# Filler matmuls on the tensor engine between the aggregation matmuls of the main block loop

A Trainium2 kernel in raw Bass, reviewed for correctness before it was run.

## The reference

~~~python
import numpy as np
import jax
import jax.numpy as jnp
def _softmax(x, axis=-1):
    return jax.nn.softmax(x, axis=axis)
def _gelu(x):
    return jax.nn.gelu(x, approximate=True)
def _silu(x):
    return jax.nn.silu(x)
def _sigmoid(x):
    return jax.nn.sigmoid(x)
def _layernorm(x, axis=-1, eps=1e-05):
    m = jnp.mean(x, axis=axis, keepdims=True)
    v = jnp.var(x, axis=axis, keepdims=True)
    return (x - m) / jnp.sqrt(v + eps)
def _scatter_add(tgt, idx, src, axis=0):
    return tgt.at[idx].add(src)
def _segment_sum(src, seg, n):
    return jax.ops.segment_sum(src, seg, n)
kernel_name = 'mk_gnn_ffn_d1_gnn_r8_68f33d'
def setup_inputs(seed: int=0):
    np.random.seed(seed)
    _w = jnp.asarray
    def _rec_inputs():
        import jax
        import jax.numpy as jnp
        _gk = jax.random.key(seed)
        x = -0.0003713 + 1 * jax.random.normal(jax.random.fold_in(_gk, 1), (6250, 256), jnp.float32)
        _s = jax.random.randint(jax.random.fold_in(_gk, 2), (50000,), 0, 6250, jnp.int32)
        _d = jax.random.randint(jax.random.fold_in(_gk, 3), (50000,), 0, 6250, jnp.int32)
        _loop = jnp.arange(6250, dtype=jnp.int32)
        src = jnp.concatenate([_s, _d, _loop])
        dst = jnp.concatenate([_d, _s, _loop])
        _o = jnp.argsort(dst, stable=True)
        src = src[_o]
        dst = dst[_o]
        edge_weight = jax.random.uniform(jax.random.fold_in(_gk, 12), (106250,), jnp.float32, 0.0, 0.999998)
        return (x, src, dst, edge_weight)
    x, src, dst, edge_weight = _rec_inputs()
    def _L0_gnn_setup():
        import jax, jax.numpy as jnp
        import numpy as np
        N = 6250
        E = 100000
        F_IN = 256
        F_OUT = 256
        key = jax.random.key(seed)
        k1, k2, k3, k4, k5, k6 = jax.random.split(key, 6)
        x = jax.random.normal(k1, (N, F_IN), dtype=jnp.float32)
        edge_index = jax.random.randint(k2, (2, E), 0, N, dtype=jnp.int64)
        edge_values = jax.random.uniform(k3, (E,), dtype=jnp.float32)
        s_w = float(np.sqrt(6.0 / (F_IN + F_OUT)))
        s_a = float(np.sqrt(6.0 / (F_OUT + 1)))
        W = jax.random.uniform(k4, (F_IN, F_OUT), dtype=jnp.float32, minval=-s_w, maxval=s_w)
        a1 = jax.random.uniform(k5, (F_OUT, 1), dtype=jnp.float32, minval=-s_a, maxval=s_a)
        a2 = jax.random.uniform(k6, (F_OUT, 1), dtype=jnp.float32, minval=-s_a, maxval=s_a)
        return {'x': x, 'edge_index': edge_index, 'edge_values': edge_values, 'W': W, 'a1': a1, 'a2': a2}
    _L0_gnn_all = _L0_gnn_setup()
    _L0_gnn_in = {k: v for k, v in _L0_gnn_all.items() if k in ('W', 'a1', 'a2')}
    del _L0_gnn_all
    def _L0_ffn_setup():
        import jax, jax.numpy as jnp
        import numpy as np
        DIM = 256
        H = 8
        D = 64
        G = 64
        INNER = H * D
        SCALE = D ** (-0.5)
        key = jax.random.key(seed)
        ks = jax.random.split(key, 12)
        B, N = (4, 2048)
        x = jax.random.normal(ks[0], (B, N, DIM), dtype=jnp.float32)
        s = lambda fan_in: 1.0 / np.sqrt(fan_in)
        W_fx = jax.random.normal(ks[1], (DIM, INNER), dtype=jnp.float32) * s(DIM)
        b_fx = jnp.zeros((INNER,), dtype=jnp.float32)
        W_x = jax.random.normal(ks[2], (DIM, INNER), dtype=jnp.float32) * s(DIM)
        b_x = jnp.zeros((INNER,), dtype=jnp.float32)
        A = jax.random.normal(ks[3], (G, D), dtype=jnp.float32)
        Q, _ = jnp.linalg.qr(A.T)
        W_slice = Q[:, :G].astype(jnp.float32)
        b_slice = jnp.zeros((G,), dtype=jnp.float32)
        W_q = jax.random.normal(ks[4], (D, D), dtype=jnp.float32) * s(D)
        W_k = jax.random.normal(ks[5], (D, D), dtype=jnp.float32) * s(D)
        W_v = jax.random.normal(ks[6], (D, D), dtype=jnp.float32) * s(D)
        W_out = jax.random.normal(ks[7], (INNER, DIM), dtype=jnp.float32) * s(INNER)
        b_out = jnp.zeros((DIM,), dtype=jnp.float32)
        temperature = jnp.ones((1, H, 1, 1), dtype=jnp.float32) * 0.5
        return {'x': x, 'W_fx': W_fx, 'b_fx': b_fx, 'W_x': W_x, 'b_x': b_x, 'W_slice': W_slice, 'b_slice': b_slice, 'W_q': W_q, 'W_k': W_k, 'W_v': W_v, 'W_out': W_out, 'b_out': b_out, 'temperature': temperature}
    _L0_ffn_all = _L0_ffn_setup()
    _L0_ffn_in = {k: v for k, v in _L0_ffn_all.items() if k in ('W_fx', 'b_fx', 'W_x', 'b_x', 'W_slice', 'b_slice', 'W_q', 'W_k', 'W_v', 'W_out', 'b_out', 'temperature')}
    del _L0_ffn_all
    return {'x': x, 'src': src, 'dst': dst, 'edge_weight': edge_weight, 'L0_gnn_W': _L0_gnn_in['W'], 'L0_gnn_a1': _L0_gnn_in['a1'], 'L0_gnn_a2': _L0_gnn_in['a2'], 'L0_ffn_W_fx': _L0_ffn_in['W_fx'], 'L0_ffn_b_fx': _L0_ffn_in['b_fx'], 'L0_ffn_W_x': _L0_ffn_in['W_x'], 'L0_ffn_b_x': _L0_ffn_in['b_x'], 'L0_ffn_W_slice': _L0_ffn_in['W_slice'], 'L0_ffn_b_slice': _L0_ffn_in['b_slice'], 'L0_ffn_W_q': _L0_ffn_in['W_q'], 'L0_ffn_W_k': _L0_ffn_in['W_k'], 'L0_ffn_W_v': _L0_ffn_in['W_v'], 'L0_ffn_W_out': _L0_ffn_in['W_out'], 'L0_ffn_b_out': _L0_ffn_in['b_out'], 'L0_ffn_temperature': _L0_ffn_in['temperature']}
def reference(x, src, dst, edge_weight, L0_gnn_W, L0_gnn_a1, L0_gnn_a2, L0_ffn_W_fx, L0_ffn_b_fx, L0_ffn_W_x, L0_ffn_b_x, L0_ffn_W_slice, L0_ffn_b_slice, L0_ffn_W_q, L0_ffn_W_k, L0_ffn_W_v, L0_ffn_W_out, L0_ffn_b_out, L0_ffn_temperature):
    import jax
    import jax.numpy as jnp
    def _L0_gnn_ref(x, edge_index, edge_values, W, a1, a2):
        import jax, jax.numpy as jnp
        import numpy as np
        N = 6250
        E = 100000
        F_IN = 256
        F_OUT = 256
        n = x.shape[0]
        row, col = (edge_index[0], edge_index[1])
        support = x @ W
        r_D = jax.nn.sigmoid(support @ a2)
        gated = r_D * support
        msg = gated[col] * edge_values[:, None]
        out = jax.ops.segment_sum(msg, row, num_segments=n)
        sumnorm = jax.ops.segment_sum(edge_values * r_D[col, 0], row, num_segments=n)
        out = out / sumnorm[:, None]
        l_D = jax.nn.softplus(out @ a1)
        out = jnp.maximum(out, 0.0) + l_D * jnp.minimum(out, 0.0)
        out = jax.nn.elu(out)
        return out
    def _L0_ffn_ref(x, W_fx, b_fx, W_x, b_x, W_slice, b_slice, W_q, W_k, W_v, W_out, b_out, temperature):
        import jax, jax.numpy as jnp
        import numpy as np
        DIM = 256
        H = 8
        D = 64
        G = 64
        INNER = H * D
        SCALE = D ** (-0.5)
        B, N, _ = x.shape
        fx_mid = (x @ W_fx + b_fx).reshape(B, N, H, D).transpose(0, 2, 1, 3)
        x_mid = (x @ W_x + b_x).reshape(B, N, H, D).transpose(0, 2, 1, 3)
        temp = jnp.clip(temperature, 0.1, 5.0)
        slice_weights = jax.nn.softmax((x_mid @ W_slice + b_slice) / temp, axis=-1)
        slice_norm = slice_weights.sum(axis=2)
        slice_token = jnp.einsum('bhnc,bhng->bhgc', fx_mid, slice_weights)
        slice_token = slice_token / (slice_norm[..., None] + 1e-05)
        q = slice_token @ W_q
        k = slice_token @ W_k
        v = slice_token @ W_v
        attn = jax.nn.softmax(jnp.einsum('bhgc,bhkc->bhgk', q, k) * SCALE, axis=-1)
        out_slice = jnp.einsum('bhgk,bhkc->bhgc', attn, v)
        out_x = jnp.einsum('bhgc,bhng->bhnc', out_slice, slice_weights)
        out_x = out_x.transpose(0, 2, 1, 3).reshape(B, N, INNER)
        return out_x @ W_out + b_out
    edge_index = jnp.stack([src, dst])
    x = x + _L0_gnn_ref(_layernorm(x, axis=-1), edge_index, edge_weight, L0_gnn_W, L0_gnn_a1, L0_gnn_a2)
    x = x + _L0_ffn_ref(_layernorm(x, axis=-1)[None], L0_ffn_W_fx, L0_ffn_b_fx, L0_ffn_W_x, L0_ffn_b_x, L0_ffn_W_slice, L0_ffn_b_slice, L0_ffn_W_q, L0_ffn_W_k, L0_ffn_W_v, L0_ffn_W_out, L0_ffn_b_out, L0_ffn_temperature)[0]
    return x
_drawn_inputs = setup_inputs
def setup_inputs(seed=0):
    import zlib
    import numpy as np
    out = dict(_drawn_inputs(seed))
    spreads = {'L0_ffn_b_fx': (0.0, 0.1),
     'L0_ffn_b_x': (0.0, 0.8),
     'L0_ffn_b_slice': (0.0, 2.0),
     'L0_ffn_b_out': (0.0, 0.1),
     'L0_ffn_temperature': (0.5, 0.6)}
    factors = {'L0_ffn_W_x': 8.0, 'L0_ffn_W_slice': 8.0, 'L0_ffn_W_q': 8.0, 'L0_ffn_W_k': 8.0}
    for name, (base, spread) in spreads.items():
        noise = np.random.default_rng([zlib.crc32(name.encode()), seed]).standard_normal(out[name].shape)
        drawn = base * np.exp(spread * noise) if base else spread * noise
        out[name] = jnp.asarray(drawn.astype(out[name].dtype))
    for name, factor in factors.items():
        out[name] = (out[name] * factor).astype(out[name].dtype)
    return out
~~~

## The kernel before

This version passed the check below.

Parts that the change does not touch are left out, as marked.

~~~python
import numpy as np
from contextlib import ExitStack
import concourse.bass as bass
from concourse import mybir
F32 = mybir.dt.float32
BF16 = mybir.dt.bfloat16
I32 = mybir.dt.int32
U8 = mybir.dt.uint8
ALU = mybir.AluOpType
ACT = mybir.ActivationFunctionType
AX = mybir.AxisListType
P = 128
N = 6250
F = 256
E = 106250
NB = -(-N // P)
TAIL = N - (NB - 1) * P
ECOL = E // P
EREST = E - ECOL * P
EC = -(-(ECOL + 1) // 32) * 32
TQ = 18
TS = TQ - 1
T = NB * TQ
OV = -(-(E // P + NB) // 2) * 2
PB = TQ * P + P
LL = NB * PB + OV * P + (EC - ECOL) * P
GC = 32
HC = GC // 2
RUN = 80
NG = EC // GC
HS = HC + 1
VB = 2 * NB
G0 = 2
assert NG % 2 == 0 and (NG - G0) * 2 == NB - 1
UG = (5, 10, 15, TQ)
BF = 5
AH = 9
H = 8
G = 64
D = 64
HG = H * G
NP2 = H // 2
GW = F + 1
U = 8
Q = 7
assert NB % Q == 0
EPS = 1e-5
SCALE = float(D) ** -0.5
# ... lines 49 to 62 left out
def build(nc, x, src, dst, ew, W, a1, a2, W_fx, b_fx, W_x, b_x, W_slice, b_slice, W_q, W_k, W_v,
          W_out, b_out, temp, out, gtab, srt, ovs):
    with ExitStack() as ctx:
        def sb(name, shape, dt=F32):
            return ctx.enter_context(nc.sbuf_tensor(name, shape, dt))
        def sem(name):
            return ctx.enter_context(nc.semaphore(name))
        bank = [ctx.enter_context(nc.psum_tensor(f"bank{i}", [P, 512], F32)) for i in range(8)]
# ... lines 71 to 75 left out
        RW = max(TQ * GW, 4736)
        SW = max(TQ * P, 2308)
# ... lines 78 to 80 left out
        S = S_t[:, 0:TQ * P].rearrange("p (u r) -> p u r", r=P)
        class Carve:
            def __init__(self, t, at, end):
                self.t, self.at, self.end = t, at, end
            def __call__(self, n, dt=F32):
                v = self.t[:, self.at:self.at + n]
                self.at += n
                assert self.at <= self.end
                return v if dt == F32 else v.bitcast(dt)
        carve = Carve(big, NB * GW, 4 * NB * P)
        rowi = carve(EC, I32)
# ... lines 92 to 167 left out
        iotap = sb("iotap", [P, 1])
        ident = sb("ident", [P, P])
        ones = sb("ones", [P, P])
        valid = sb("valid", [P, NB])
# ... lines 172 to 191 left out
        RI, ZD, ZA, EX, LG, LD, VA, LV, RS, NW, NM = range(11)
# ... lines 193 to 339 left out
        LAST = NB - 1
# ... lines 341 to 420 left out
        def _(pool):
# ... lines 422 to 433 left out
            def send(g, k, h):
                if isinstance(g, int) and g == 0 and h == 0:
                    pool.wait_ge(s_zdma, 32)
                else:
                    pool.wait_ge(s_run, g * 32 + h * 16)
                pool.wait_ge(s_idx0, g + (1 + h))
# ... lines 440 to 455 left out
            def scatter(i, k, start=False):
                for n, t in enumerate((packf, ewf)):
                    if n == 1 or not start:
                        pool.wait_ge(s_scat[k], i * 32 * U + n * 16 * U)
                    if n == 1:
                        pool.sem_inc(s_tick, 1)
                        pool.tensor_scalar(ring_s[:, k, :], ring_s[:, k, :], LL, None, ALU.add)
                    else:
                        pool.tensor_copy(ring_s[:, k, :], sloti[:, ds((i * 2 + k) * U, U)])
                    pool.tensor_copy(ring_r[:, k, :], t[:, ds((i * 2 + k) * U, U)]).then_inc(s_stage, 1)
# ... lines 466 to 516 left out
        def _(dve):
# ... lines 518 to 530 left out
            dve.wait_ge(s_const, 8)
            v.tensor_scalar(ident[:, :], iota[:, :], iotap[:, 0:1], None, ALU.is_equal)
            v.tensor_scalar(lower, iota[:, :], iotap[:, 0:1], None, ALU.is_gt)
            v.tensor_scalar(lowerb, iota[:, :], iotap[:, 0:1], None, ALU.is_gt)
# ... lines 535 to 667 left out
            def both(g, k, i, last=False):
                if i is None:
                    place(g - 1, 1 - k)
                rank(g, k, None if last else g + 1, None if i is None else i - 1)
            both(G0, 0, None)
            both(G0 + 1, 1, 1)
# ... lines 674 to 824 left out
            def softmax(b, start=False):
# ... lines 826 to 834 left out
                v.tensor_tensor(heads(sw[:, :]), heads(lg[:, :]),
                                hm[:, 2, :].unsqueeze(2).broadcast_to([P, H, G]), ALU.mult).then_inc(s_sw, 1)
            def main(b, k, left, start=False):
                if left >= 1:
                    select(b + 1, 1 - k, AH, TQ)
                take(b, k, left == 0)
                if left >= 2:
                    decode(b + 2, k)
                gnn(b)
                if left >= 2:
                    select(b + 2, k, 0, AH)
                if left == 0:
                    v.memset(W3[:, :, :], 0.0).then_inc(s_w3z, 1)
                softmax(b, start)
# ... lines 849 to 999 left out
            xtrans(LAST, 0, False)
            gate(LAST, 0, False)
            gated(LAST, 0)
            def main(b, start=False):
                act.wait_ge(s_z1, b + 1)
                a.activation(col(EX), col(ZA), ACT.Exp).then_inc(s_l1, 1)
                act.wait_ge(s_l1, b * 2 + 1)
                a.activation(col(LG), col(EX), ACT.Ln, bias=1.0).then_inc(s_l1, 1)
                if not start:
                    act.wait_ge(s_x1, b)
                a.activation(pos[:, :], ag[:, 0:F], ACT.Relu, scale=col(RI)).then_inc(s_rel, 1)
                act.wait_ge(s_l2, b + 1)
                a.activation(neg[:, :], neg[:, :], ACT.Exp, scale=col(LD)).then_inc(s_ex, 1)
                step.n = 1
                step.loop = b
                guess(b + 2, col(RS), col(LV), col(VA))
                act.wait_ge(s_rs, b + 2)
                if not start:
                    act.wait_ge(s_M, b)
                a.activation(xn[:, :], res[:, ds(b, 1), :].rearrange("p o f -> p (o f)"), ACT.Identity,
                             bias=col(NM), scale=col(RS)).then_inc(s_xn, 1)
                if not start:
                    keep(b - 1)
                act.wait_ge(s_xt, b + NB + 1)
                if not start:
                    act.wait_ge(s_lm, b)
                a.copy(xT[:, :], bank[6][:, 0:F]).then_inc(s_xc, 1)
                act.wait_ge(s_ls, b + 1)
                a.activation(lg[:, :], lg[:, :], ACT.Exp).then_inc(s_le, 1)
            def keep(b):
                act.wait_ge(s_wt, b + 1)
                a.copy(swt[:, :, ds(b * P, P)], bank[7][:, :].rearrange("p (c n) -> p c n", n=P)).then_inc(s_wc, 1)
            act.wait_ge(s_free, 1)
            act.wait_ge(s_ovd, 1)
            main(0, True)
            with act.Fori(1, NB) as b:
                main(b)
            keep(LAST)
            act.wait_ge(s_mn, 1)
            for c in range(2, NP2):
                m = a.activation(Mn[:, c, :], bank[3][:, (c % 2) * F:(c % 2 + 1) * F], ACT.Identity, bias=zcol[:, 0:1],
                                 scale=nrm[:, 1, c:c + 1])
            m.then_inc(s_ma, 1)
            act.wait_ge(s_mid, 1)
            a.copy(MnT[:, 1, :], bank[5][:, :]).then_inc(s_ma, 1)
            act.wait_ge(s_mid, 3)
            a.copy(kc[:, :, :], bank[5][:, 0:NP2 * G].rearrange("p (c n) -> p c n", n=G))
            v6 = bank[6][:, :].rearrange("p (c n) -> p c n", n=P)
            a.copy(vd[0:G, :, 0:G], v6[0:G, :, 0:G])
            a.copy(vd[G:P, :, G:P], v6[G:P, :, G:P]).then_inc(s_ma, 1)
            act.wait_ge(s_mic, 5)
            a.activation(al[:, :, :], al[:, :, :], ACT.Exp, scale=SCALE).then_inc(s_mia, 1)
            act.wait_ge(s_mid, 7)
            a.copy(Pm[:, 2:4, :], bank[7][:, :].rearrange("p (c f) -> p c f", f=F)).then_inc(s_ma, 1)
            def load(b, k, first):
                if not first:
                    act.wait_ge(s_o, b - 1)
                a.copy(stg[:, k, :].rearrange("p (c n) -> p c n", n=P), swt[:, :, ds(b * P, P)]).then_inc(s_wl, 1)
            load(0, 0, True)
            load(1, 1, True)
            with act.Fori(1, NB // 2) as i:
                for k in range(2):
                    load(i * 2 + k, k, False)
            load(LAST, 0, False)
        @block.tensor
        def _(pe):
            def mm(o, l, r, start=True, stop=True):
                return nc.tensor.matmul(o, l, r, start=start, stop=stop, skip_group_check=True)
            def above(g, k):
                pe.wait_ge(s_flag, g + 1)
                if not (isinstance(g, int) and g == 0):
                    pe.wait_ge(s_bs, g)
                for j in range(HC // 2):
                    m = mm(bank[0][:, 0:VB], lowerb, folded[k][:, :, :, j], j == 0, j == HC // 2 - 1)
                m.then_inc(s_base, 1)
            def quads(g, k):
                pe.wait_ge(s_prod, g + 1)
                if not (isinstance(g, int) and g < 2):
                    pe.wait_ge(s_out, g - 1)
                for n in range(0, NB * GC, P):
                    w = min(P, NB * GC - n)
                    m = mm(bank[1 + 4 * k][:, F:F + w], identb, prod[:, n:n + w], n == 0, n + P >= NB * GC)
                m.then_inc(s_quad, 1)
            def put(g, k, h):
                pe.wait_ge(s_hv, g * 2 + h + 1)
                pe.wait_ge(s_hs, g * 2 + h + 1)
                for j in range(HC):
                    m = mm(bank[1 + 4 * k][0:VB, h * RUN:(h + 1) * RUN], hot_v[h][:, j, :, :].rearrange("p v b -> p (v b)"),
                           hot_s[h][:, j, :], j == 0, j == HC - 1)
                m.then_inc(s_put, 1)
            def add(lo, hi, k, h, start=False):
                return mm(bank[2][0:VB, lo:hi], cntp[k][:, h, :, :].rearrange("p v b -> p (v b)"),
                          oneb[:, lo:hi], start, False)
            def total(g, k):
                pe.wait_ge(s_cp, g + 1)
                if not (isinstance(g, int) and g == 0):
                    pe.wait_ge(s_idx0, g + 1)
                    add(1, 2, 1 - k, 1)
                add(0, 2, k, 0, isinstance(g, int) and g == 0)
                add(0, 1, k, 1).then_inc(s_tot, 1)
            def transposes(n, src, ps):
                pe.wait_ge(s_xn, n + 1)
                for c in range(2):
                    t = nc.tensor.transpose(ps[:, c * P:(c + 1) * P], src[:, c * P:(c + 1) * P], ident[:, :])
                t.then_inc(s_xt, 1)
            def xtrans(b, k, first):
                if not first:
                    pe.wait_ge(s_xc, b - 1)
                transposes(b, xn1[:, k, :], bank[6 + k])
            def support(b, k, first):
                pe.wait_ge(s_xc, b + 1)
                if not first:
                    pe.wait_ge(s_gt, b - 1)
                mm(bank[3 + k][:, 0:GW], xT1[:, k, 0:P], Wg[:, 0, :], True, False)
                mm(bank[3 + k][:, 0:GW], xT1[:, k, P:F], Wg[:, 1, :], False, True).then_inc(s_gm, 1)
            def both(g, k, i, last=False):
                first = isinstance(i, int) and i == 0
                if not last:
                    above(g + 1, 1 - k)
                for j in range(2):
                    xtrans(i * 2 + j, j, first)
                quads(g, k)
                total(g, k)
                put(g, k, 0)
                put(g, k, 1)
                for j in range(2):
                    support(i * 2 + j, j, first)
            pe.wait_ge(s_dve, 2)
            above(0, 0)
            above(1, 1)
            pe.wait_ge(s_w, 16 * len(wloads))
            for k in range(2):
                for c in range(NP2):
                    t = nc.tensor.transpose(bank[6 + k][:, c * P:(c + 1) * P], Wxr[:, k, c // 2, (c % 2) * P:(c % 2 + 1) * P], ident[:, :])
                t.then_inc(s_wxt, 1)
            pe.wait_ge(s_wxc, 2)
            for c in range(NP2):
                for k in range(2):
                    mm(bank[4 + k][:, c * P:(c + 1) * P], WxT[:, c, k * P:(k + 1) * P], Ws2[:, :])
                m = mm(bank[3][0:1, c * P:(c + 1) * P], bxc[:, c:c + 1], Ws2[:, :])
            m.then_inc(s_wxs, 1)
            quads(0, 0)
            total(0, 0)
            put(0, 0, 0)
            put(0, 0, 1)
            above(2, 0)
            quads(1, 1)
            total(1, 1)
            pe.wait_ge(s_wxd, 1)
            put(1, 1, 0)
            put(1, 1, 1)
            both(G0, 0, 0)
            both(G0 + 1, 1, 1)
            with pe.Fori(1, (NG - G0) // 2 - 1) as i:
                for k in range(2):
                    both(i * 2 + (G0 + k), k, i * 2 + k)
            both(NG - 2, 0, NG - 2 - G0)
            both(NG - 1, 1, NG - 1 - G0, True)
            pe.wait_ge(s_long, 1)
            nc.tensor.transpose(bank[0][0:1, 0:P], part[:, 1:2], ident[:, :])
            nc.tensor.transpose(bank[0][0:1, P:2 * P], part[:, 4:5], ident[:, :]).then_inc(s_longt, 1)
            xtrans(LAST, 0, False)
            support(LAST, 0, False)
            pe.wait_ge(s_slow, 1)
            slow = pe.to_reg(pe.value_load(slowi[0:1, 0:1], min_val=0, max_val=1))
            with pe.If_ne(slow, 0):
                pe.wait_ge(s_cnt, 1)
                mm(bank[0][:, 0:NB], lower, cnt[:, :])
                mm(bank[0][:, 64:64 + NB], ones[:, :], cnt[:, :]).then_inc(s_pre, 1)
                pe.wait_ge(s_nov, 1)
                nov = pe.value_load(novi[0:1, 0:1], min_val=1, max_val=OV)
                mm(bank[0][0:NB, 128:129], ctf[0:1, :], ones[0:1, 0:1]).then_inc(s_ctc, 1)
                pe.wait_ge(s_ge, 2)
                for c in range(2):
                    w = OV // 2
                    m = mm(bank[1 + c][0:1, 0:w], ones[0:NB, 0:1], ge[0:NB, c * w:(c + 1) * w])
                m.then_inc(s_gs, 1)
                pe.wait_ge(s_off, 1)
                with pe.Fori(0, nov) as t:
                    pe.wait_ge(s_orow, t * 16 + 16)
                    pe.wait_ge(s_oS, t * 4 + 4)
                    pe.wait_ge(s_oadd, t + 1)
                    mm(bank[0][:, 0:GW], oS, orow).then_inc(s_oseg, 1)
            pe.wait_ge(s_zs, 1)
            pe.wait_ge(s_need, 1)
            pe.wait_ge(s_gt, NB)
            pe.wait_ge(s_wxd, 1)
            pe.wait_ge(s_ovd, 1)
            for c in (2, 3, 5):
                mm(bank[c][:, :], zrow[0:1, 0:P], bxs[:, :], True, False)
            def segment(b, k, lo, hi, start=False):
                for u in range(lo, hi):
                    if u < TS:
                        pe.wait_ge(s_row[u], b * 16 + 16)
                    else:
                        pe.wait_ge(s_row[u], pe.value_load(neededi[0:1, 1, ds(b, 1)], min_val=16, max_val=16 * NB))
                    pe.wait_ge(s_S, b * TQ + u + 1)
                    if u == 0 and not start:
                        pe.wait_ge(s_ev, b - 1)
                    mm(bank[k][:, 0:GW], S[:, u, :], rows[:, u, :], u == 0, u == TQ - 1).then_inc(s_seg, 1)
            def spin(n):
                for _ in range(n):
                    mm(bank[1][:, 0:P], ident[:, :], ident[:, :])
            def logits(b, start=False):
                if not start:
                    pe.wait_ge(s_ls, b)
                mm(bank[4][:, :], ones[0:1, :], bxs[:, :], True, False)
                pe.wait_ge(s_xc, b + NB + 1)
                mm(bank[4][:, :], xT[:, 0:P], Wxs[:, 0, :], False, False)
                mm(bank[4][:, :], xT[:, P:F], Wxs[:, 1, :], False, True).then_inc(s_lm, 1)
            def sums(b, start=False):
                pe.wait_ge(s_sw, b + 1)
                if not start:
                    pe.wait_ge(s_wc, b)
                for c in range(NP2):
                    t = nc.tensor.transpose(bank[7][:, c * P:(c + 1) * P], sw[:, c * P:(c + 1) * P], ident[:, :])
                t.then_inc(s_wt, 1)
                for c in range(NP2):
                    w = sw[:, c * P:(c + 1) * P]
                    mm(bank[2 + c // 2][:, (c % 2) * F:(c % 2 + 1) * F], w, xn[:, :], False, False)
                    m = mm(bank[5][:, c:c + 1], w, valid[:, ds(b, 1)], False, False)
                m.then_inc(s_M, 1)
            def main(b, k, left, start=False, second=False):
                if left:
                    segment(b + 1, 1 - k, 0, 4, start)
                if not start:
                    sums(b - 1, second)
                if left:
                    segment(b + 1, 1 - k, 4, 10)
                if not left:
                    spin(8)
                transposes(b + NB, xn[:, :], bank[6][:, 0:F])
                if left:
                    segment(b + 1, 1 - k, 10, 12)
                logits(b, start)
                if left:
                    segment(b + 1, 1 - k, 12, TQ)
            segment(0, 0, 0, TQ, True)
            main(0, 0, True, True)
            main(1, 1, True, False, True)
            with pe.Fori(1, NB // 2) as i:
                for k in range(2):
                    main(i * 2 + k, k, True)
            main(LAST, 0, False)
            spin(11)
            sums(LAST)
            mic = [0]
            ma = [0]
            def waitmic(n=1, act=0):
                mic[0] += n
                pe.wait_ge(s_mic, mic[0])
                if act:
                    ma[0] += act
                    pe.wait_ge(s_ma, ma[0])
            spin(5)
            pe.wait_ge(s_wc, NB)
            pe.wait_ge(s_w3, 16 * len(late))
            waitmic(1, 1)
            for c in range(NP2):
                for f in range(2):
                    nc.tensor.transpose(bank[4 + f][:, c * P:(c + 1) * P], Mn[:, c, f * P:(f + 1) * P], ident[:, :])
                t = nc.tensor.transpose(bank[6][0:1, c * P:(c + 1) * P], nrm[:, 2, c:c + 1], ident[:, :])
            t.then_inc(s_mid, 1)
            spin(3)
            waitmic(1, 1)
            for c in range(NP2):
                o = bank[7][:, c * P:(c + 1) * P]
                cs = slice(c * P, (c + 1) * P)
                mm(o, Wfx[:, 0, cs], MnT[:, 0, cs], True, False)
                mm(o, Wfx[:, 1, cs], MnT[:, 1, cs], False, False)
                m = mm(o, bfx[:, cs], nbT[:, cs], False, True)
            m.then_inc(s_mid, 1)
            spin(5)
            waitmic()
            for c in range(NP2):
                mm(bank[4][:, c * P:(c + 1) * P], W3[:, 0, :], tokd[:, c, :])
                mm(bank[5][:, c * G:(c + 1) * G], W3[:, 1, :], tokc[:, c, :])
                m = mm(bank[6][:, c * P:(c + 1) * P], tokd[:, c, :], W3[:, 2, :])
            m.then_inc(s_mid, 1)
            spin(3)
            waitmic(1, 1)
            for c in range(NP2):
                m = mm(bank[7][:, c * G:(c + 1) * G], qd[:, c, :], kc[:, c, :])
            m.then_inc(s_mid, 1)
            spin(9)
            waitmic(2)
            for c in range(NP2):
                t = nc.tensor.transpose(bank[4][:, c * P:(c + 1) * P], ad[:, c, :], ident[:, :])
            t.then_inc(s_mid, 1)
            spin(2)
            waitmic()
            for c in range(NP2):
                m = mm(bank[5][:, c * P:(c + 1) * P], vd[:, c, :], aT[:, c, :])
            m.then_inc(s_mid, 1)
            spin(2)
            waitmic()
            for c in range(NP2):
                m = mm(bank[6 + c // 2][:, (c % 2) * F:(c % 2 + 1) * F], oT[:, c, :], Wo[:, c, :])
            m.then_inc(s_mid, 1)
            spin(3)
            waitmic(1, 1)
            def product(b, k, first):
                pe.wait_ge(s_wl, b + 1)
                if not first:
                    pe.wait_ge(s_os, b - 1)
                for c in range(NP2):
                    m = mm(bank[4 + k][:, 0:F], stg[:, k, c * P:(c + 1) * P], Pm[:, c, :], c == 0, c == NP2 - 1)
                m.then_inc(s_o, 1)
            product(0, 0, True)
            product(1, 1, True)
            with pe.Fori(1, NB // 2) as i:
                for k in range(2):
                    product(i * 2 + k, k, False)
            product(LAST, 0, False)
_INS = ['x', 'src', 'dst', 'edge_weight', 'L0_gnn_W', 'L0_gnn_a1', 'L0_gnn_a2', 'L0_ffn_W_fx', 'L0_ffn_b_fx',
        'L0_ffn_W_x', 'L0_ffn_b_x', 'L0_ffn_W_slice', 'L0_ffn_b_slice', 'L0_ffn_W_q', 'L0_ffn_W_k', 'L0_ffn_W_v',
        'L0_ffn_W_out', 'L0_ffn_b_out', 'L0_ffn_temperature']
def kernel(**inputs):
    import numpy as _np
    import concourse.bacc as _bacc
    from concourse import mybir as _mybir
    from concourse.bass_utils import run_bass_kernel_spmd as _run
    nc = _bacc.Bacc("TRN2", target_bir_lowering=False, num_devices=1)
    arrays, args = {}, []
    for name in _INS:
        a = _np.ascontiguousarray(inputs[name])
        arrays[f"in_{name}_dram"] = a
        args.append(nc.dram_tensor(f"in_{name}_dram", a.shape, _mybir.dt.from_np(a.dtype), kind="ExternalInput").ap())
    out = nc.dram_tensor("out_0_dram", (N, F), F32, kind="ExternalOutput").ap()
    gtab = nc.dram_tensor("gated_rows_dram", (NB * P, GW), F32, kind="Internal").ap()
    srt = nc.dram_tensor("sorted_edges_dram", (2 * LL, 1), F32, kind="Internal").ap()
    ovs = nc.dram_tensor("overflow_sums_dram", (P, NB, GW), F32, kind="Internal").ap()
    build(nc, *args, out, gtab, srt, ovs)
    r = _run(nc, [arrays], core_ids=[0])
    return r.results[0]["out_0_dram"]
~~~

## The change

The main loop leaves the tensor engine waiting between the aggregation matmuls of one block and the transposes and logits of the previous one, and a waiting array drops to half clock. The change puts identity matmuls into those gaps: one after each of edge tiles 4 to 9, and eight more before the transposes of `xn`. They write columns 257 to 384 of the bank that the aggregation is using. Those columns lie beyond the 257 that hold the sums, so no further bank is needed. The last block keeps its existing `spin(8)`.

~~~diff
--- before.py
+++ after.py
@@ -1196,8 +1196,13 @@
                     pe.wait_ge(s_S, b * TQ + u + 1)
                     if u == 0 and not start:
                         pe.wait_ge(s_ev, b - 1)
                     mm(bank[k][:, 0:GW], S[:, u, :], rows[:, u, :], u == 0, u == TQ - 1).then_inc(s_seg, 1)
+                    if 4 <= u < 10:
+                        idle(k, 1)
+            def idle(k, n):
+                for _ in range(n):
+                    mm(bank[k][:, 257:257 + P], ident[:, :], ident[:, :])
             def spin(n):
                 for _ in range(n):
                     mm(bank[1][:, 0:P], ident[:, :], ident[:, :])
             def logits(b, start=False):
@@ -1225,9 +1230,11 @@
                 if not start:
                     sums(b - 1, second)
                 if left:
                     segment(b + 1, 1 - k, 4, 10)
-                if not left:
+                if left:
+                    idle(1 - k, 8)
+                else:
                     spin(8)
                 transposes(b + NB, xn[:, :], bank[6][:, 0:F])
                 if left:
                     segment(b + 1, 1 - k, 10, 12)
~~~

## The check

The check is the build for the chip, then a run in the instruction-level simulator with its race detector on. The run must end, and the outputs must be finite and agree with the reference within bounds. The ways it can end:

A. it passes
B. a data race: two accesses to the same memory (SBUF, PSUM or DRAM) that nothing orders, a PSUM bank conflict among them
C. a semaphore race: a wait that different increments can meet, or an increment or clear that is not ordered with a wait and can change what the wait sees
D. deadlock or hang: instructions wait on each other for ever, whether the build finds the cycle, the simulator stops, or the run times out
E. NaN or inf turns up in an output or on the way
F. wrong values: finite, but they differ from the reference by more than the check allows
G. a read of memory that was never written or still holds another tile's data, or an access out of bounds
H. the build refuses the kernel: no space, an operand or instruction that the hardware rules do not allow, or a check of the builder such as low-precision accumulation
I. the chip stops the program with an error

## The review, before the run

**Build and shapes.** `idle` is defined after `segment` but before the first call, `segment(0, 0, 0, TQ, True)`, so the closure resolves. `k`, `u` and `left` are Python values, also inside `Fori`. Columns 257:385 stay inside the 512 fp32 columns of one bank. `ident` is already an operand of `spin` and of the transposes. `mm` passes `skip_group_check=True`, so the group check will not object to a second group opened in a bank.

**Semaphores.** `idle` neither waits nor increments. `s_seg` still rises 18 times per block, and every existing wait sees the same counts. The matmuls add time but no dependency, so there is no new deadlock.

**Races on the bank.**
- In `main(b, k, left)` the fillers go to `bank[1 - k]`, the bank of block b+1.
- Block b-1 was the previous user. Its eviction is covered by `pe.wait_ge(s_ev, b - 1)`, taken at `u == 0` of block b+1 and therefore before any filler.
- Blocks 0 and 1 skip that wait. They follow `s_need` and `s_ovd`, which already cover the segment's own writes. Those writes include column 256, where the `quads` output begins.
- All fillers precede tile 17 of the same block. PE completes matmuls in order, so a reader that waits for the full `s_seg` count cannot meet a filler.
- `bank[k]`, which the vector engine may be reading for block b, is not touched by the fillers of that trip.

**Accumulation state: the least trusted place.** The aggregation is one group of 18 matmuls, `mm(bank[k][:, 0:GW], S[:, u, :], rows[:, u, :], u == 0, u == TQ - 1)`. Only tile 0 has start set.

The filler is `mm(bank[k][:, 257:257 + P], ident[:, :], ident[:, :])`, with the default `start=True`. The Trainium skill's PSUM page says that such a matmul clears the written bits over the whole 2 KiB bank in every quadrant it writes, not just over its own columns. The output spans 128 partitions, so all four quadrants are cleared. The data in columns 0:257 stays but its bits go clear, and the next matmul without start overwrites it.

Trip by trip for one block:
- Tiles 0 to 4 accumulate, then a filler clears the bits.
- Tile 5 overwrites the sum of tiles 0 to 4, and a filler clears again. The same happens through tile 9.
- Eight more fillers run for every block but block 0, whose tiles all run before `main`.
- Tile 10 overwrites, and tiles 11 to 17 accumulate.

The evicted bank holds tiles 10 to 17 only. Ten of 18 tiles are lost, which is 1280 edge slots. A block averages 106250 / 49 ≈ 2168 edges, so more than half of its edges vanish. Column 256, the normaliser, loses the same edges. The ratio becomes an average over a subset, or nothing at all for a node whose edges all sit in early tiles. This is far outside any rounding tolerance and reaches every block.

The older code respects this rule. Banks 2, 3 and 5 get one whole-bank start, `mm(bank[c][:, :], zrow[0:1, 0:P], bxs[:, :], True, False)`, and `sums` then uses only `False`. The older `spin` writes `bank[1]` only after that bank's last aggregation group has closed.

**Wrong values or NaN.** Some rows may now have a zero normaliser. The 49·128 − 6250 = 22 padding rows of the last block presumably had one before, and the full-width scalar path in `main` handled them in a passing version. A guard on the reciprocal therefore very likely exists in the omitted lines, giving a finite zero. If that guard covers only padding rows, 0·inf would appear instead.

**Numerics otherwise.** The filler results are identity values that nothing in the shown code reads.

Chances: A 7%, B 3%, C 1%, D 1%, E 8%, F 77%, G 1%, H 2%, I 0%.

Forecast: F

## The result

The version produced NaN or inf.

~~~text
NonfiniteError: bc has 1 nonfinite elements, 0.78125%
~~~

## The repair

A later version passed the same check. Against the failing version:

~~~diff
--- before.py
+++ after.py
@@ -1192,22 +1192,22 @@
                     if u < TS:
                         pe.wait_ge(s_row[u], b * 16 + 16)
                     else:
                         pe.wait_ge(s_row[u], pe.value_load(neededi[0:1, 1, ds(b, 1)], min_val=16, max_val=16 * NB))
                     pe.wait_ge(s_S, b * TQ + u + 1)
                     if u == 0 and not start:
                         pe.wait_ge(s_ev, b - 1)
                     mm(bank[k][:, 0:GW], S[:, u, :], rows[:, u, :], u == 0, u == TQ - 1).then_inc(s_seg, 1)
                     if 4 <= u < 10:
-                        idle(k, 1)
-            def idle(k, n):
+                        idle(1)
+            def idle(n):
                 for _ in range(n):
-                    mm(bank[k][:, 257:257 + P], ident[:, :], ident[:, :])
+                    mm(bank[6][:, F:F + P], ident[:, :], ident[:, :])
             def spin(n):
                 for _ in range(n):
                     mm(bank[1][:, 0:P], ident[:, :], ident[:, :])
             def logits(b, start=False):
                 if not start:
                     pe.wait_ge(s_ls, b)
                 mm(bank[4][:, :], ones[0:1, :], bxs[:, :], True, False)
                 pe.wait_ge(s_xc, b + NB + 1)
                 mm(bank[4][:, :], xT[:, 0:P], Wxs[:, 0, :], False, False)
@@ -1226,19 +1226,19 @@
                 m.then_inc(s_M, 1)
             def main(b, k, left, start=False, second=False):
                 if left:
                     segment(b + 1, 1 - k, 0, 4, start)
                 if not start:
                     sums(b - 1, second)
                 if left:
                     segment(b + 1, 1 - k, 4, 10)
                 if left:
-                    idle(1 - k, 8)
+                    idle(8)
                 else:
                     spin(8)
                 transposes(b + NB, xn[:, :], bank[6][:, 0:F])
                 if left:
                     segment(b + 1, 1 - k, 10, 12)
                 logits(b, start)
                 if left:
                     segment(b + 1, 1 - k, 12, TQ)
             segment(0, 0, 0, TQ, True)
~~~

## Why

The fault is the destination of the new filler, `mm(bank[k][:, 257:257 + P], ident[:, :], ident[:, :])`. It runs with the default `start=True` in the bank where an aggregation group is still open.

That group is `mm(bank[k][:, 0:GW], S[:, u, :], rows[:, u, :], u == 0, u == TQ - 1)`: 18 matmuls, of which only tile 0 starts. The Trainium skill's PSUM page states that a starting matmul clears the written bits of the whole 2 KiB bank in every quadrant it writes. The filler covers 128 partitions, so all four quadrants lose their bits. Being in columns 257:385, away from the sums in 0:257, protects the data but not the bits.

Order of events for one block:
- Tiles 0 to 4 accumulate, and the filler after tile 4 clears the bits.
- Tile 5 finds clear bits and overwrites. Each tile up to 9 does the same, with a filler after it.
- Tile 10 overwrites once more, and tiles 11 to 17 add to it. The bank ends with tiles 10 to 17 only.
- The eight fillers of `idle(1 - k, 8)`, which run for every block but block 0, come between tiles 9 and 10 and find the bits of columns 0:257 already clear.

So 10 × 128 = 1280 edge slots per block are lost, out of about 106250 / 49 ≈ 2168 edges. Column 256, the normaliser, loses the same edges.

The message fits a normaliser of zero. One element at 0.78125% means an operand of 128 elements, which is the size of a per-partition column such as the `col(RI)` used as a scale.

A rough count supports this. Suppose a block's slots fill from the front and an edge's slot does not depend on its row. About 41% of edges then survive. A row has one self-loop plus about 16 random edges, so it loses all of them with probability near 0.59 · exp(−16 · 0.41) ≈ 8e-4. That is about 0.1 row per block and about five rows in all, so a single bad element in the first affected block is what to expect. A zero sum in such an emptied row would, unless guarded, turn its reciprocal into inf. A merely reduced sum gives a ratio that is still a weighted mean of `support` rows, which has no reason to overflow.

The repair moves the filler to `mm(bank[6][:, F:F + P], ident[:, :], ident[:, :])`. That line alone removes the fault. The numbers and positions of fillers are unchanged, and `idle(1)` and `idle(8)` only drop an argument that is no longer needed. It is a cure, not a silencing:
- No group that accumulates over several matmuls stands open in bank 6 during the loop. Besides the fillers, the tensor engine writes there only the transposes of `xn`, in columns 0:F.
- ScalarE reads those columns in `a.copy(xT[:, :], bank[6][:, 0:F])`. `logits` waits `pe.wait_ge(s_xc, b + NB + 1)` before the next trip's fillers, and those fillers come before that trip's transposes.
- For block 0, `support(LAST, 0, False)` has already waited for the earlier copy out of bank 6.

Not settled: `bc` is not defined in the lines shown, so the instruction, the block, and whether the element was inf or NaN are open. The reciprocal and its treatment of padding rows are in lines left out. How far the finite rows deviated was not run.

## On a chip

The fault would do harm on a chip: by the Trainium skill's PSUM page the bits are cleared there over the same bank and quadrants, and no error is raised. Every block would lose the sums of tiles 0 to 9, giving wrong rows and probably inf or NaN in the few emptied ones. This was not run on a chip.

## The review in hindsight

The review named the cause: the filler's start clears the open group's bits, and only tiles 10 to 17 survive. It chose F where the run gave E.

As far as the message shows, the step that went wrong is "A guard on the reciprocal therefore very likely exists in the omitted lines, giving a finite zero." It was drawn from the padding rows of a passing version. That version passing shows only that padding rows were dealt with somehow. It says nothing about a real row with a zero sum, because the reference's `_loop` gives each real row a self-loop and so at least one edge. Real rows never tested such a guard before the change.

The review did name the way out, "If that guard covers only padding rows, 0·inf would appear instead", yet gave E only 8%. It also did not count the emptied rows. Its own figures, 1280 of 2168 edges lost, with about 17 edges per row, give about five such rows if an edge's slot does not depend on its row, so the zero normaliser was likely rather than marginal. The check stops at a nonfinite value on the way, before any comparison with the reference, so E stood ahead of F in order.

## What to carry to other kernels

A filler or warm-up matmul with start set belongs in a bank where no accumulation group is open, and the accesses of the other engines to that bank have to be checked as well. Disjoint columns do not help, because the clear covers the whole bank in the quadrants written. When lost partial sums feed a divisor, count how many divisors can reach zero before predicting finite wrong values. A guard inferred from padding rows is no evidence for real rows.
